# A change to a kernel

A Trainium2 kernel in raw Bass. Each change is traced through the code before it is run; then its result is given, and at the end why.

## The inputs

From the reference program:

~~~python
kernel_name = 'mk_gnn_resnorm_d4_gnn_r64_4387b3'
~~~

The reference program's inputs, by name, type and shape:

~~~text
x: float32 [100000, 32]
src: int32 [25000]
dst: int32 [25000]
edge_attr_10: float32 [25000, 10]
edge_attr_3: float32 [25000, 3]
edge_weight: float32 [25000]
L1_gnn_fc1_w1: float32 [10, 16]
L1_gnn_fc1_w2: float32 [16, 512]
L1_gnn_fc2_w1: float32 [10, 16]
L1_gnn_fc2_w2: float32 [16, 384]
L3_gnn_laplacian_lambda_max: float32 [1]
L3_gnn_cheb_W: float32 [32, 96]
L3_gnn_cheb_b: float32 [32]
L3_gnn_gat_Wsrc: float32 [32, 32]
L3_gnn_gat_bsrc: float32 [32]
L3_gnn_gat_Wdst: float32 [32, 32]
L3_gnn_gat_bdst: float32 [32]
L3_gnn_gat_attn: float32 [1, 1, 32]
L3_gnn_gat_bias: float32 [32]
~~~

## The kernel

This version passes the check below. Parts that the changes do not touch are left out, as marked.

~~~python
import concourse.bass as bass
from concourse import mybir
from contextlib import ExitStack
def gnn_resnorm_kernel(nc, x, dst_ext, src_idx, ea10_t, ea3, ew, w1cat, fc1_w2, fc2_w2, lam,
                       cheb_wt, cheb_b, wsrc_t, bsrc, wdst_t, bdst, attn, gat_bias, out):
    fp32, i32, u8 = mybir.dt.float32, mybir.dt.int32, mybir.dt.uint8
    ALU = mybir.AluOpType
    ACT = mybir.ActivationFunctionType
    AX = mybir.AxisListType.X
    N, F = x.shape
    P = 128
    K = src_idx.shape[1]
    EP = P * K
    KF = K * F
    NONE = 200000
    EPS = 1e-5
# ... lines 17 to 23 stand in the diff
    T1 = 7
    N1 = K // T1
    LC = 14
    LW = KF // LC
# ... lines 28 to 30 left out
    WC = W1C + W2C
    S3 = 3.0 ** 0.5
# ... lines 33 to 39 stand in the diff
    L1_LINKS = 14
    node_tab = nc.dram_tensor("node_tab", [N, 2], fp32).ap()
    deg_tab = nc.dram_tensor("deg_tab", [N, 1], fp32).ap()
# ... lines 43 to 49 stand in the diff
    ctx = ExitStack()
    with ctx:
        def sb(name, shape, dt=fp32):
            return ctx.enter_context(nc.sbuf_tensor(name, shape, dt))
        def sem(name):
            return ctx.enter_context(nc.semaphore(name))
        gates = sb("gates", [P, K, 8])
        XS, XD, G, A, B, C = (sb(n, [P, KF]) for n in ("XS", "XD", "G", "A", "B", "C"))
        mask_f = sb("mask_f", [P, KF + 4], u8)
        U = sb("U", [P, 3 * T1 * P])
        r3 = sb("r3", [P, K * 3])
        last = sb("last", [P, K])
# ... lines 62 to 64 left out
        live = sb("live", [P, K])
        norms = sb("norms", [P, 4, K])
        n3s, n3d, n2s, n2d = (norms[:, i, :] for i in range(4))
        n3live = sb("n3live", [P, K])
        cs1 = sb("cs1", [P, K])
        idx_last = sb("idx_last", [P, K], i32)
        ptr = sb("ptr", [P, K], i32)
        s1, s2, s3 = (sb(n, [P, K]) for n in ("s1", "s2", "s3"))
        ident = sb("ident", [P, P])
        M = sb("M", [P, P])
        MT = sb("MT", [P, P])
        cr = sb("cr", [P, F])
        flag = sb("flag", [1, 1], i32)
        tick = sb("tick", [P, 8])
        c_bias = sb("c_bias", [P, F])
        c_attn = sb("c_attn", [P, F])
        cols = sb("cols", [P, 8])
        cb, bs_c, bd_c, lam_c, nre, rm1, rm2, nre2 = (cols[:, i:i + 1] for i in range(8))
# ... lines 83 to 86 left out
        src_g, dst_g, add_to = (U[:, 1024 + K * i:1024 + K * (i + 1)].bitcast(i32) for i in range(3))
# ... lines 88 to 104 left out
        few_w, few_acc, few_row = (B[:, KCF * i:KCF * (i + 1)] for i in range(3))
        few_g, few_c0 = (C[:, KCF * i:KCF * (i + 1)] for i in range(2))
        few_mask = C[:, 2 * KCF:2 * KCF + KCF // 4].bitcast(u8)
        gt = gates[:].rearrange("p k w -> p (k w)")
        MF = gt[:, 0:P]
# ... lines 110 to 116 left out
        BD = [U[:, P * i:P * (i + 1)] for i in range(5)]
        Wa, Wb, Wc = (U[:, P * i:P * (i + 1)] for i in range(5, 8))
# ... lines 119 to 125 left out
        psC = ctx.enter_context(nc.psum_tensor("psC", [P, 512], fp32))
        def row(t):
            return t[:, 0:KF].rearrange("p (k f) -> p k f", f=F)
        def row_t(t):
            return t[:, 0:KF].rearrange("p (k f) -> p f k", f=F)
        def fm(t):
            return t[:, 0:KF].rearrange("p (f k) -> p f k", k=K)
        def over_f(s):
            return s.unsqueeze(2).broadcast_to([P, s.shape[1], F])
        def over_f_fm(s):
            return s.unsqueeze(1).broadcast_to([P, F, s.shape[1]])
# ... lines 137 to 162 left out
        ids_back = sem("ids_back")
        equal_ready = sem("equal_ready")
# ... lines 165 to 171 stand in the diff
        sums_used = sem("sums_used")
        ptr_ready = sem("ptr_ready")
        hist_done = sem("hist_done")
        xd_got = sem("xd_got")
        xs_got = sem("xs_got")
# ... lines 177 to 183 left out
        scan_done = sem("scan_done")
        carry_done = sem("carry_done")
        table_ready = sem("table_ready")
        table_stored = sem("table_stored")
        got = [sem(f"got{i}") for i in range(GC)]
        ticked = sem("ticked")
# ... lines 190 to 210 left out
        f_exit = sem("f_exit")
        f_put = sem("f_put")
        f_back = sem("f_back")
# ... lines 214 to 226 left out
        x3_ready = sem("x3_ready")
        x3_spilled = sem("x3_spilled")
        xd_free = sem("xd_free")
        x3_back = sem("x3_back")
        lin_in = sem("lin_in")
        lin_part = sem("lin_part")
        lin_mm = sem("lin_mm")
        lin_out = sem("lin_out")
        ex_in = sem("ex_in")
        ex_out = sem("ex_out")
        res_ready = sem("res_ready")
# ... lines 238 to 240 left out
        agg_v = agg_tab.rearrange("(p k) f -> p (k f)", p=P)
        sum_v = out_tab[0:N, :].rearrange("(p c r) f -> p c (r f)", p=NP, c=ND)
        node_v = deg_tab.rearrange("(p c r) w -> p c (r w)", p=NP, c=ND)
        DX = [B[0:NP, u * RC * F:(u + 1) * RC * F] for u in range(2)]
# ... lines 245 to 249 left out
        def _(sp):
# ... lines 251 to 265 left out
            sp.wait_ge(zeros_ready, 1)
            sp.dma_start(out_tab[0:N, :].rearrange("(p a r) f -> p a (r f)", p=NP, a=25),
# ... lines 268 to 274 stand in the diff
            def store_table(r):
                sp.wait_ge(table_ready, r + 1)
                sp.dma_start(agg_v, A[:]).then_inc(table_stored, 16)
# ... lines 278 to 281 left out
            with sp.If(few > 0):
                with sp.Fori(0, L0_ROUNDS - 1) as i:
# ... lines 284 to 295 stand in the diff
            for u in range(2):
                sp.dma_start(ea[u], ea10_t[:, u * T1 * P:(u + 1) * T1 * P]).then_inc(ea_in[u], 16)
            with sp.Fori(0, N1 // 2 - 1) as i:
                for u in range(2):
                    sp.wait_ge(hid_mm, i * 2 + u + 1)
                    sp.dma_start(ea[u], ea10_t[:, bass.ds((i * 2 + 2 + u) * (T1 * P), T1 * P)]).then_inc(ea_in[u], 16)
# ... lines 302 to 315 left out
            def dense_span(w):
                sp.wait_ge(dense_go, w + 1)
                t0, t1 = SPANS[w]
                for t in range(t0, min(t0 + 2, t1)):
                    load_dense(t)
                for t in range(t0, t1):
                    if t > t0:
                        sp.wait_ge(sums_used, t)
                    sp.dma_start(DS, sum_v[:, t, :]).then_inc(sums_in, 16)
                    if t > t0:
                        sp.wait_ge(dense_ready, t)
                        sp.dma_start(out_v[:, t - 1, :], DX[(t - 1) % 2]).then_inc(dense_stored[(t - 1) % 2], 16)
                        if t + 1 < t1:
                            sp.wait_ge(dense_stored[(t - 1) % 2], 16 * ((t - 1) // 2 + 1))
                            load_dense(t + 1)
                sp.wait_ge(dense_ready, t1)
# ... lines 332 to 343 stand in the diff
            for u in range(2):
                sp.wait_ge(dense_stored[u], 16 * (ND // 2))
        @block.gpsimd
        def _(pool):
            for j, (sm, n) in enumerate(((hist_mm, 2), (hid_ready, 1), (wts_ready, 1), (l1_used[0], 1),
                                         (l1_used[1], 1), (ticked, 1))):
                nc.gpsimd.memset(tick[:, j:j + 1], 0.0).then_inc(sm, n)
# ... lines 351 to 372 left out
            def gather(dst, table, idx, bound, k, w=F):
                return nc.gpsimd.indirect_dma_start(dst[:, k * w:(k + 1) * w], None, table,
                                                    bass.IndirectOffsetOnAxis(idx[:, k:k + 1], 0),
                                                    bounds_check=bound, oob_is_err=False)
# ... lines 377 to 386 left out
            for k in range(K):
# ... lines 388 to 396 stand in the diff
                    gather(G, agg_tab, ptr, EP - 1, k).then_inc(got[k // KG], 16)
            pool.wait_ge(mode_ready, 1)
            few = pool.value_load(flag[0:1, 0:1], min_val=0, max_val=1)
            with pool.If(few > 0):
# ... lines 401 to 406 left out
                for r in range(KC):
                    gather(few_g, x, f_src.bitcast(i32), N - 1, r).then_inc(f_x_got, 16)
                pool.wait_ge(f_seg_put, 16 * KC)
                for r in range(KC):
                    gather(f_pos, few_pos, f_ptr.bitcast(i32), EP - 1, r, 1).then_inc(f_pos_got, 16)
                pool.wait_ge(f_pos_ready, 1)
                for i in range(L0_ROUNDS - 1):
# ... lines 414 to 430 stand in the diff
                    pool.wait_ge(g_stored, i * 16 + 16)
# ... lines 432 to 447 stand in the diff
                nc.gpsimd.indirect_dma_start(out_tab, bass.IndirectOffsetOnAxis(add_to[:, k:k + 1], 0),
                                             C[:, k * F:(k + 1) * F], None, bounds_check=N + P - 1,
# ... lines 450 to 464 stand in the diff
            pe.wait_ge(iota_done, 7)
            for t in range(2):
                pe.wait_ge(bc_ready, t + 1)
                nc.tensor.matmul(psC[:, P * t:P * (t + 1)], bcm, ident[:], start=True, stop=True).then_inc(bc_done, 1)
            def carry(q, src, matrix, width=F):
                pe.wait_ge(scan_done, q + 1)
                rhs = fm(src)[:, :, K - 1] if matrix is M else fm(src)[:, :, 0]
                nc.tensor.matmul(psC[:, 0:F], matrix[:], rhs, start=True, stop=True).then_inc(carry_done, 1)
# ... lines 473 to 494 left out
            with pe.Fori(0, K) as k:
                pe.wait_ge(diag_ready, k + 1)
                nc.tensor.matmul(psC[:, 0:P], ones[:], diag[:], start=True, stop=True).then_inc(same_done, 1)
            pe.wait_ge(count_ready, 1)
            nc.tensor.matmul(psC[0:1, 0:P], f_one[:, 0:1], ident[:], start=True, stop=True).then_inc(count_done, 1)
            pe.wait_ge(mode_ready, 1)
            few = pe.value_load(flag[0:1, 0:1], min_val=0, max_val=1)
            with pe.If(few > 0):
                pe.wait_ge(f_first_ready, 1)
                nc.tensor.matmul(psC[:, 0:P], bcm, ident[:], start=True, stop=True).then_inc(f_first_done, 1)
                with pe.Fori(0, L0_ROUNDS - 1) as i:
# ... lines 506 to 516 stand in the diff
            with pe.Fori(0, N1 // 2) as i:
# ... lines 518 to 533 left out
            carry(4, C, M)
            carry(5, C, MT)
            with pe.Fori(0, K) as k:
                pe.wait_ge(diag_ready, k + (K + 1))
# ... lines 538 to 550 stand in the diff
                    for i, (t, w) in enumerate(pairs):
# ... lines 552 to 569 stand in the diff
            carry(q + 4, B, M)
        @block.scalar
        def _(act):
            nstd = [0]
            def sqrt(t):
# ... lines 575 to 585 stand in the diff
                    W = (B, C)[u][:, 0:T1 * WC].rearrange("p (t w) -> p t w", w=WC)
                    act.wait_ge(hid_mm, n + 1)
                    nc.scalar.activation(hid, psH[0:H, 0:T1 * P], ACT.Relu, scale=float(HIN) ** -0.5).then_inc(hid_ready, 1)
# ... lines 589 to 603 left out
            def dense_roots(w):
                for t in range(*SPANS[w]):
                    sqrt(s1[0:NP, 0:2 * RC])
                    sqrt(s1[0:NP, 0:RC])
# ... lines 608 to 636 stand in the diff
            steps = [0]
            loop = [None, 0, dve_step]
            def link(ins):
                steps[0] += 1
                ins.then_inc(loop[2], 1)
                n = steps[0]
                dve.wait_ge(loop[2], n if loop[0] is None else loop[0] * loop[1] + n)
            nstd = [0]
            def root(ins):
                ins.then_inc(var_ready, 1)
                nstd[0] += 1
                dve.wait_ge(std_ready, nstd[0])
# ... lines 649 to 698 left out
            def take_carry(q):
                dve.wait_ge(carry_done, q + 1)
                link(v.tensor_copy(cr[:], psC[:, 0:F]))
            def segment_sums(q, msg, acc, res):
                v.tensor_tensor_scan(acc[:], mask_f[:, 0:KF], msg[:], 0.0, ALU.mult, ALU.add).then_inc(scan_done, 1)
                dve.wait_ge(scan_done, q + 1)
                take_carry(q)
                for f in range(F):
                    o = v.scalar_tensor_tensor(row(res)[:, :, f], m_first[:], cr[:, f:f + 1], fm(acc)[:, f, :],
                                               ALU.mult, ALU.add)
                return o
            def spread(q, msg, acc):
                v.tensor_tensor_scan(acc[:, ::-1], mask_f[:, 1:KF + 1][:, ::-1], msg[:, ::-1], 0.0,
                                     ALU.mult, ALU.add).then_inc(scan_done, 1)
                dve.wait_ge(scan_done, q + 1)
                take_carry(q)
                for f in range(F):
# ... lines 716 to 730 stand in the diff
            link(v.tensor_tensor(s2[:], node_row[:, :, 0], last[:], ALU.mult))
            v.tensor_tensor_scan(s1[:, ::-1], mask_f[:, 1:K + 1][:, ::-1], s2[:, ::-1], 0.0,
                                 ALU.mult, ALU.add).then_inc(scan_done, 1)
            dve.wait_ge(scan_done, 2)
# ... lines 735 to 753 left out
            base = steps[0]
# ... lines 755 to 787 left out
            with dve.If(few > 0):
# ... lines 789 to 855 left out
                link(v.tensor_copy(f_place, f_place.bitcast(i32)))
                link(v.memset(f_pos, 0.0))
                v.memset(few_g, 0.0).then_inc(f_seg_ready, 1)
                link(v.tensor_scalar(f_cs1, f_deg, 1.0, None, ALU.max))
# ... lines 860 to 865 stand in the diff
                dve.wait_ge(f_x_got, 16 * KC)
                def f_fm(t):
                    return t.rearrange("p (f k) -> p f k", k=KC)
                def f_rt(t):
                    return t.rearrange("p (k f) -> p f k", f=F)
# ... lines 871 to 873 left out
                dve.wait_ge(f_pos_got, 16 * KC)
# ... lines 875 to 879 left out
                with dve.Fori(0, L0_ROUNDS - 1) as i:
# ... lines 881 to 889 left out
                    v.tensor_copy(cr[:, 0:1], cr[:, 0:1]).then_inc(f_table, 1)
                    for h in range(2):
                        ks = slice(h * KC // 2, (h + 1) * KC // 2)
                        dve.wait_ge(f_got[h], i * (8 * KC) + 8 * KC)
                        link(v.tensor_tensor(f_fm(few_w)[:, :, ks], f_rt(few_g)[:, :, ks],
                                             f_cs1[:, ks].unsqueeze(1).broadcast_to([P, F, KC // 2]), ALU.mult))
                        link(v.tensor_tensor(f_fm(few_w)[:, :, ks], f_fm(few_w)[:, :, ks], f_fm(few_c0)[:, :, ks],
                                             ALU.add))
# ... lines 898 to 906 stand in the diff
                root(v.memset(f_low, 1.0))
                dve.wait_ge(xs_got, 16 * K)
                link(v.tensor_tensor(fm(A), row_t(XS), over_f_fm(n3live[:]), ALU.mult))
                link(v.memset(G[:], 1.0))
                link(v.tensor_scalar(C[:], A[:], 0.1, None, ALU.mult))
                base = steps[0]
                PASS = 2 + 2 * GC
                with dve.Fori(0, L0_ROUNDS - 1) as i:
# ... lines 915 to 923 left out
                    v.tensor_copy(cr[:, 0:1], cr[:, 0:1]).then_inc(g_table, 1)
                    for c in range(GC):
                        dve.wait_ge(g_got[c], i * (16 * KG) + 16 * KG)
                        ks = slice(c * KG, (c + 1) * KG)
                        link(v.tensor_tensor(fm(A)[:, :, ks], row_t(G)[:, :, ks], over_f_fm(cs1[:, ks]), ALU.mult))
# ... lines 929 to 936 stand in the diff
            link(v.tensor_scalar(s1[:], s1[:], 0.9, None, ALU.mult))
            link(v.tensor_tensor(fm(C), row_t(A), over_f_fm(s1[:]), ALU.mult))
# ... lines 939 to 950 stand in the diff
            dve.wait_ge(deg_idx_ready, 2)
# ... lines 952 to 957 left out
            base = steps[0]
# ... lines 959 to 1028 left out
            segment_sums(4, B, C, A).then_inc(table_ready, 1)
            dve.wait_ge(table_ready, 2)
            link(v.tensor_tensor(fm(B), row_t(A), over_f_fm(last[:]), ALU.mult))
# ... lines 1032 to 1043 stand in the diff
            with dve.Fori(0, K) as k:
                loop[0], loop[1] = k, 0
                v.tensor_scalar(diag[:], ident[:], srcf[:, bass.ds(k, 1)], None, ALU.mult).then_inc(diag_ready, 1)
                dve.wait_ge(same_done, k + (K + 1))
                v.tensor_scalar(bcq, psC[:, 0:P], srcf[:, bass.ds(k, 1)], None, ALU.is_equal).then_inc(equal_ready, 1)
# ... lines 1049 to 1054 stand in the diff
            z1, z4 = s1[0:NP, 0:RC], s1[0:NP, RC:2 * RC]
            z2, z3 = s2[0:NP, 0:RC], s3[0:NP, 0:RC]
            def wide(z):
                return z.unsqueeze(2).broadcast_to([NP, RC, F])
            def dense_span(w):
                v.tensor_copy(cr[:, 0:1], c_bias[:, 0:1]).then_inc(dense_go, 1)
                for t in range(*SPANS[w]):
                    X = DX[t % 2].rearrange("p (r f) -> p r f", f=F)
                    deg = DN[t % 2]
                    def centre():
                        link(v.tensor_reduce(z1, X, AX, ALU.add))
                        link(v.tensor_scalar(z1, z1, -1.0 / F, None, ALU.mult))
                        link(v.tensor_tensor(X, X, wide(z1), ALU.add))
                    def squares():
                        link(v.tensor_tensor(Q, X, X, ALU.mult))
                        link(v.tensor_reduce(z2, Q, AX, ALU.add))
                    dve.wait_ge(x_in[t % 2], 32 * (t // 2 + 1))
                    centre()
                    squares()
                    link(v.tensor_scalar(z2, z2, 1.0 / F, None, ALU.mult))
                    link(v.tensor_scalar(z1, z2, 1.21, EPS, ALU.mult, ALU.add))
                    link(v.reciprocal(z1, z1))
                    link(v.tensor_scalar(z1, z1, 1.21, None, ALU.mult))
                    link(v.tensor_tensor(z2, z2, z1, ALU.mult))
                    link(v.tensor_scalar(z3, z2, EPS, None, ALU.add))
                    link(v.reciprocal(z3, z3))
                    link(v.tensor_tensor(z1, z1, z3, ALU.mult))
                    link(v.tensor_scalar(z4, deg, 1.0, None, ALU.add))
                    link(v.reciprocal(z4, z4))
                    root(v.tensor_scalar(z3, z4, 1.0, None, ALU.add))
                    link(v.tensor_tensor(z1, z1, z3, ALU.mult))
                    link(v.tensor_tensor(X, X, wide(z1), ALU.mult))
                    dve.wait_ge(sums_in, 16 * (t + 1))
                    link(v.tensor_tensor(S, S, wide(z4), ALU.mult))
                    v.tensor_tensor(X, X, S, ALU.add).then_inc(sums_used, 1)
                    dve.wait_ge(sums_used, t + 1)
                    for layer in (2, 3):
                        centre()
                        squares()
                        root(v.tensor_scalar(z1, z2, 1.0 / F, EPS, ALU.mult, ALU.add))
                        link(v.reciprocal(z1, z1))
                        o = v.tensor_tensor(X, X, wide(z1), ALU.mult)
                        if layer == 2:
                            link(o)
                            link(v.tensor_tensor(X, X, c_bias[0:NP, :].unsqueeze(1).broadcast_to([NP, RC, F]), ALU.add))
                    o.then_inc(dense_ready, 1)
                    dve.wait_ge(dense_ready, t + 1)
            def dense_out(w):
# ... lines 1103 to 1145 stand in the diff
                    link(v.scalar_tensor_tensor(B[:, cs], XS[:, cs], rm1, B[:, cs], ALU.mult, ALU.add))
                    link(v.tensor_tensor(fm(A)[:, :, ks], row_t(B)[:, :, ks], over_f_fm(n3s[:, ks]), ALU.mult))
                segment_sums(q + 1, A, C, A).then_inc(table_ready, 1)
                dve.wait_ge(table_ready, r + 2)
                link(v.transpose(C[:], XS[:]))
# ... lines 1151 to 1191 stand in the diff
            v.tensor_copy(A[:, 0:P], s2[:, K - 1:K].broadcast_to([P, P])).then_inc(scan_done, 1)
            link(v.tensor_scalar(A[:, P:2 * P], MT[:], BIG, -BIG, ALU.mult, ALU.add))
            dve.wait_ge(carry_done, q + 2)
# ... lines 1195 to 1200 left out
            v.tensor_tensor_scan(s1[:, ::-1], mask_f[:, 1:K + 1][:, ::-1], s2[:, ::-1], 0.0,
                                 ALU.mult, ALU.add).then_inc(scan_done, 1)
            dve.wait_ge(scan_done, q + 3)
            fix(q + 2, m_last)
            v.tensor_tensor(s2[:], s3[:], s1[:], ALU.subtract).then_inc(ex_in, 1)
            dve.wait_ge(ex_out, 1)
            v.tensor_tensor_scan(s1[:], msk, s2[:], 0.0, ALU.mult, ALU.add).then_inc(scan_done, 1)
            dve.wait_ge(scan_done, q + 4)
            fix(q + 3, m_first)
            link(v.tensor_scalar(s1[:], s1[:], 1e-6, None, ALU.max))
# ... lines 1211 to 1221 stand in the diff
    import numpy as np
    import concourse.bacc as bacc
    from concourse.bass_utils import run_bass_kernel_spmd
    P, E = 128, src.shape[0]
    K = -(-E // P)
# ... lines 1227 to 1262 left out
~~~

## The check

Each version is built for the chip and then run in the instruction-level simulator with its race detector on. The run must end, and the outputs must be finite and agree with the reference within bounds. A version can fail by a data race, a semaphore race, a deadlock, NaN or inf, wrong values, a read of memory that it has not written, or a refusal by the build. The simulator fills memory that was never written with NaN and refuses most reads of bytes that still belong to an earlier tile.

## Change 1, to the kernel above

~~~diff
--- before.py
+++ after.py
@@ -17,7 +17,7 @@
     BIG = 1e30
     NP, NR = 125, N // 125
     ND = 10
-    SPANS = ((0, 3), (3, 4), (4, 6), (6, 8), (8, 10))
+    SPANS = ((0, 4), (4, 6), (6, 8), (8, 10))
     RC = NR // ND
     GC = 7
     KG = K // GC
@@ -33,7 +33,8 @@
     L0_ROUNDS = 10
     KC = 64
     FEW_MAX = KC
-    XS_FILL = -(-K // (L0_ROUNDS - 1))
+    XS_FIRST = 56
+    XS_FILL = -(-(K - XS_FIRST) // (L0_ROUNDS - 1))
     EC = P * KC
     KCF = KC * F
     PACK = 32768
@@ -43,7 +44,6 @@
     out_tab = nc.dram_tensor("out_tab", [N + P, F], fp32).ap()
     few_tab = nc.dram_tensor("few_tab", [EC, F], fp32).ap()
     few_pos = nc.dram_tensor("few_pos", [EP, 1], fp32).ap()
-    few_out = nc.dram_tensor("few_out", [EP, F], fp32).ap()
     ids_tab = nc.dram_tensor("ids_tab", [P, 4 * K], fp32).ap()
     agg_tab = nc.dram_tensor("agg_tab", [EP, F], fp32).ap()
     x3_tab = nc.dram_tensor("x3_tab", [P, KF], fp32).ap()
@@ -165,7 +165,7 @@
         merged_mm = sem("merged_mm")
         merged_ready = sem("merged_ready")
         added = sem("added")
-        out_s_got = sem("out_s_got")
+        out_s_got = [sem(f"out_s_got{i}") for i in range(GC)]
         out_d_got = sem("out_d_got")
         dense_go = sem("dense_go")
         sums_in = sem("sums_in")
@@ -268,7 +268,7 @@
                          zeros[0:NP, :].unsqueeze(1).broadcast_to([NP, 25, 1024])).then_inc(out_zeroed, 16)
             sp.dma_start(out_tab[N:N + P, :], zeros[:, 0:F]).then_inc(out_zeroed, 16)
             sp.dma_start(few_pos.rearrange("(p k) o -> p (k o)", p=P), zeros[:, 0:K]).then_inc(few_zeroed, 16)
-            sp.dma_start(few_out.rearrange("(p a r) f -> p a (r f)", p=P, a=7),
+            sp.dma_start(agg_tab.rearrange("(p a r) f -> p a (r f)", p=P, a=7),
                          zeros[:, 0:KF // 7].unsqueeze(1).broadcast_to([P, 7, KF // 7])).then_inc(few_zeroed, 16)
             sp.wait_ge(stage_ready, 1)
             sp.dma_start(deg_tab.rearrange("(p c) w -> p (c w)", p=NP), stage).then_inc(deg_stored, 16)
@@ -284,12 +284,12 @@
                     sp.wait_ge(f_table, i + 1)
                     sp.dma_start(few_tab.rearrange("(p k) f -> p (k f)", p=P), few_row).then_inc(f_stored, 16)
                 sp.wait_ge(f_put, 16 * KC)
-                sp.dma_start(G[:], few_out.rearrange("(p k) f -> p (k f)", p=P)).then_inc(f_back, 16)
+                sp.dma_start(A[:], agg_v).then_inc(f_back, 16)
             with sp.Else():
                 with sp.Fori(0, L0_ROUNDS - 1) as i:
                     sp.wait_ge(g_table, i + 1)
                     sp.dma_start(agg_v, A[:]).then_inc(g_stored, 16)
-            store_table(0)
+                store_table(0)
             sp.wait_ge(w2_free, 1)
             sp.dma_start(w2_sb[0:H // 2, 0:W1C], fc1_w2).then_inc(s_w2, 16)
             sp.dma_start(w2_sb[H // 2:H, W1C:WC], fc2_w2).then_inc(s_w2, 16)
@@ -332,12 +332,12 @@
                 sp.dma_start(out_v[:, t1 - 1, :], DX[(t1 - 1) % 2]).then_inc(dense_stored[(t1 - 1) % 2], 16)
             sp.wait_ge(added, 16 * K)
             dense_span(0)
+            sp.wait_ge(x3_ready, 1)
+            sp.dma_start(x3_tab, XD[:]).then_inc(x3_spilled, 16)
             for r in range(4):
                 store_table(2 + r)
-                if r == 0:
-                    sp.wait_ge(x3_ready, 1)
-                    sp.dma_start(x3_tab, XD[:]).then_inc(x3_spilled, 16)
-                dense_span(1 + r)
+                if 1 + r < len(SPANS):
+                    dense_span(1 + r)
             sp.wait_ge(xd_free, 1)
             sp.dma_start(XD[:], x3_tab).then_inc(x3_back, 16)
             sp.wait_ge(res_stored, 16 * K)
@@ -388,9 +388,11 @@
                 gather(node_s, node_tab, src_g, N - 1, k, 2).then_inc(node_s_got, 16)
             for k in range(K):
                 gather(XD, x, dst_g, N - 1, k).then_inc(xd_got, 16)
+            for k in range(XS_FIRST):
+                gather(XS, x, src_g, N - 1, k).then_inc(xs_got, 16)
             pool.wait_ge(ptr_ready, 1)
-            def gather_round(r):
-                pool.wait_ge(ticked, r + L0_ROUNDS)
+            def gather_round(r, ticks):
+                pool.wait_ge(ticked, r + ticks)
                 pool.wait_ge(table_stored, r * 16 + 16)
                 nc.gpsimd.tensor_tensor(tick[:, 5:6], ident[:, 0:1], ident[:, 0:1], ALU.add).then_inc(ticked, 1)
                 for k in range(K):
@@ -414,17 +416,19 @@
                     pool.wait_ge(f_stored, i * 16 + 16)
                     for r in range(KC):
                         gather(few_g, few_tab, f_pos.bitcast(i32), EC - 1, r).then_inc(f_got[2 * r // KC], 16)
-                    for k in range(XS_FILL * i, min(K, XS_FILL * (i + 1))):
+                    for k in range(XS_FIRST + XS_FILL * i, min(K, XS_FIRST + XS_FILL * (i + 1))):
                         gather(XS, x, src_g, N - 1, k).then_inc(xs_got, 16)
                 pool.wait_ge(ticked, 1)
                 nc.gpsimd.memset(tick[:, 5:6], 0.0).then_inc(ticked, L0_ROUNDS - 1)
                 pool.wait_ge(f_exit, 1)
                 for r in range(KC):
-                    nc.gpsimd.indirect_dma_start(few_out, bass.IndirectOffsetOnAxis(f_edge.bitcast(i32)[:, r:r + 1], 0),
+                    nc.gpsimd.indirect_dma_start(agg_tab, bass.IndirectOffsetOnAxis(f_seg.bitcast(i32)[:, r:r + 1], 0),
                                                  few_row[:, r * F:(r + 1) * F], None, bounds_check=EP - 1,
                                                  oob_is_err=False).then_inc(f_put, 16)
+                pool.wait_ge(f_put, 16 * KC)
+                nc.gpsimd.memset(tick[:, 6:7], 0.0).then_inc(table_stored, 16)
             with pool.Else():
-                for k in range(K):
+                for k in range(XS_FIRST, K):
                     gather(XS, x, src_g, N - 1, k).then_inc(xs_got, 16)
                 with pool.Fori(0, L0_ROUNDS - 1) as i:
                     pool.wait_ge(ticked, i + 1)
@@ -432,16 +436,17 @@
                     nc.gpsimd.tensor_tensor(tick[:, 5:6], ident[:, 0:1], ident[:, 0:1], ALU.add).then_inc(ticked, 1)
                     for k in range(K):
                         gather(G, agg_tab, ptr, EP - 1, k).then_inc(g_got[k // KG], 16)
-            gather_round(0)
+            gather_round(0, L0_ROUNDS)
             pool.wait_ge(deg_stored, 16)
             pool.wait_ge(deg_idx_ready, 2)
             for n2, idx in ((n2d, s1), (n2s, s2)):
                 for k in range(K):
                     gather(n2, deg_tab, idx[:].bitcast(i32), N - 1, k, 1).then_inc(deg_got, 16)
-            gather_round(1)
+            pool.wait_ge(table_stored, 32)
             pool.wait_ge(ids_back, 16)
             pool.wait_ge(out_zeroed, 32)
             for k in range(K):
+                gather(G, agg_tab, ptr, EP - 1, k).then_inc(got[k // KG], 16)
                 pool.wait_ge(merged_ready, k + 1)
                 if k:
                     pool.wait_ge(added, 16 * k)
@@ -450,15 +455,17 @@
                                              oob_is_err=True, compute_op=ALU.add).then_inc(added, 16)
             pool.wait_ge(added, 16 * K)
             for k in range(K):
-                gather(G, out_tab, src_g, N - 1, k).then_inc(out_s_got, 16)
+                gather(C, out_tab, dst_g, N - 1, k).then_inc(out_d_got, 16)
+            pool.wait_ge(dense_go, 1)
             for k in range(K):
-                gather(C, out_tab, dst_g, N - 1, k).then_inc(out_d_got, 16)
+                gather(G, out_tab, src_g, N - 1, k).then_inc(out_s_got[k // KG], 16)
             with pool.Fori(2, 6) as r:
-                gather_round(r)
+                gather_round(r, L0_ROUNDS - 1)
             for u in range(2):
                 pool.wait_ge(dense_stored[u], 16 * (ND // 2))
-            pool.wait_ge(res_ready, 1)
             for k in range(K):
+                if k % KG == 0:
+                    pool.wait_ge(res_ready, k // KG + 1)
                 scatter(out, A, idx_last, k).then_inc(res_stored, 16)
         @block.tensor
         def _(pe):
@@ -506,11 +513,14 @@
                     pe.wait_ge(f_scan, i + 1)
                     nc.tensor.matmul(psC[:, 0:F], MF, few_acc.rearrange("p (f k) -> p f k", k=KC)[:, :, KC - 1],
                                      start=True, stop=True).then_inc(f_carry, 1)
+                pe.wait_ge(scan_done, 3)
+                nc.tensor.matmul(psC[:, 0:F], MF, few_acc.rearrange("p (f k) -> p f k", k=KC)[:, :, KC - 1],
+                                 start=True, stop=True).then_inc(carry_done, 1)
             with pe.Else():
                 with pe.Fori(0, L0_ROUNDS - 1) as i:
                     pe.wait_ge(g_scan, i + 1)
                     nc.tensor.matmul(psC[:, 0:F], M[:], fm(B)[:, :, K - 1], start=True, stop=True).then_inc(g_carry, 1)
-            carry(2, B, M)
+                carry(2, B, M)
             carry(3, B, MT)
             pe.wait_ge(s_small, 16 * 18)
             pe.wait_ge(s_w2, 32)
@@ -538,13 +548,10 @@
                 nc.tensor.matmul(psC[:, 0:P], ones[:], diag[:], start=True, stop=True).then_inc(same_done, 1)
                 pe.wait_ge(equal_ready, k + 1)
                 nc.tensor.matmul(psC[:, P:P + F], B[:, 0:P], A[:, bass.ds(k * F, F)], start=True, stop=True).then_inc(merged_mm, 1)
-            def linear(n, pairs, parts=None):
-                if parts is None:
-                    pe.wait_ge(lin_in, n - n // 4 + 1)
-                for c in range(LC):
-                    g = n * LC + c
-                    if parts is not None and c % (LC // GC) == 0:
-                        pe.wait_ge(lin_part, parts + c // (LC // GC) + 1)
+            taken = [0]
+            def linear(pairs, chunks=range(LC)):
+                for c in chunks:
+                    g = taken[0]
                     if g >= 4:
                         pe.wait_ge(lin_out, g - 3)
                     o = psW[:, (g // 2) % 2, 512 * (g % 2):512 * (g % 2) + LW]
@@ -552,18 +559,29 @@
                         mm = nc.tensor.matmul(o, w, t[:, c * LW:(c + 1) * LW], start=(i == 0),
                                               stop=(i == len(pairs) - 1))
                     mm.then_inc(lin_mm, 1)
+                    taken[0] += 1
             for layer in range(2):
                 q = 6 + 2 * layer
                 carry(q, B, M)
-                linear(4 * layer, [(C, Wa), (A, Wb)])
+                pe.wait_ge(lin_in, 3 * layer + 1)
+                linear([(C, Wa), (A, Wb)])
                 carry(q + 1, C, M)
-                linear(4 * layer + 1, [(C, Wa), (XS, Wb)])
-                linear(4 * layer + 2, [(C, Wc), (XD, ident[:])])
-                linear(4 * layer + 3, [(C, Wc), (XS, ident[:])], parts=layer * GC)
-            linear(8, [(C, BD[3])])
-            linear(9, [(C, BD[4])])
+                pe.wait_ge(lin_in, 3 * layer + 2)
+                linear([(C, Wa), (XS, Wb)])
+                pe.wait_ge(lin_in, 3 * layer + 3)
+                linear([(C, Wc), (XD, ident[:])])
+                if layer == 1:
+                    pe.wait_ge(lin_out, taken[0])
+                    linear([(B, BD[4])])
+                    carry(10, XD, MT)
+                for g in range(GC):
+                    pe.wait_ge(lin_part, layer * GC + g + 1)
+                    cc = range(LC // GC * g, LC // GC * (g + 1))
+                    linear([(C, Wc), (XS, ident[:])], cc)
+                    if layer == 1:
+                        pe.wait_ge(lin_out, taken[0])
+                        linear([(B, BD[3])], cc)
             q = 10
-            carry(q, B, MT)
             carry1(q + 1, ident[:], A[:, 0:P])
             carry1(q + 2, s1[:, 0:1], MT[:])
             carry1(q + 3, s1[:, K - 1:K], M[:])
@@ -575,11 +593,14 @@
                 act.wait_ge(var_ready, nstd[0] + 1)
                 nc.scalar.activation(t, t, ACT.Sqrt).then_inc(std_ready, 1)
                 nstd[0] += 1
+            def sqrt_groups():
+                for g in range(GC):
+                    sqrt(s2[:, g * KG:(g + 1) * KG])
             sqrt(s2[:])
             sqrt(norms[:, 0:2, :].rearrange("p a k -> p (a k)"))
             sqrt(f_low)
             sqrt(s2[:])
-            sqrt(s2[:])
+            sqrt_groups()
             with act.Fori(0, N1 // 2) as i:
                 for u in range(2):
                     n = i * 2 + u
@@ -608,29 +629,36 @@
                     sqrt(s1[0:NP, 0:RC])
             dense_roots(0)
             sqrt(s2[:])
-            sqrt(s2[:])
-            def take(n, dst, func, bias=None):
-                for c in range(LC):
-                    g = n * LC + c
+            sqrt_groups()
+            taken = [0]
+            def take(dst, func, bias=None, chunks=range(LC)):
+                for c in chunks:
+                    g = taken[0]
                     act.wait_ge(lin_mm, g + 1)
                     o = psW[:, (g // 2) % 2, 512 * (g % 2):512 * (g % 2) + LW]
                     if bias is None:
                         nc.scalar.activation(dst[:, c * LW:(c + 1) * LW], o, func).then_inc(lin_out, 1)
                     else:
                         nc.scalar.activation(dst[:, c * LW:(c + 1) * LW], o, func, bias=bias).then_inc(lin_out, 1)
+                    taken[0] += 1
             act.wait_ge(x3_spilled, 16)
             for layer in range(2):
-                take(4 * layer, XD, ACT.Identity, cb)
+                take(XD, ACT.Identity, cb)
                 dense_roots(1 + 2 * layer)
-                take(4 * layer + 1, XS, ACT.Identity, cb)
-                take(4 * layer + 2, B, ACT.Relu)
-                dense_roots(2 + 2 * layer)
-                take(4 * layer + 3, B, ACT.Relu)
-            take(8, B, ACT.Identity, bs_c)
-            take(9, B, ACT.Identity, bd_c)
+                take(XS, ACT.Identity, cb)
+                take(B, ACT.Relu)
+                if layer == 0:
+                    dense_roots(2)
+                else:
+                    take(C, ACT.Identity, bd_c)
+                for g in range(GC):
+                    cc = range(LC // GC * g, LC // GC * (g + 1))
+                    take(B, ACT.Relu, chunks=cc)
+                    if layer == 1:
+                        take(A, ACT.Identity, bs_c, chunks=cc)
             act.wait_ge(ex_in, 1)
             nc.scalar.activation(s2[:], s2[:], ACT.Exp).then_inc(ex_out, 1)
-            sqrt(s2[:])
+            sqrt_groups()
         @block.vector
         def _(dve):
             v = nc.vector
@@ -716,15 +744,18 @@
                     o = v.scalar_tensor_tensor(fm(acc)[:, f, :], m_last[:], cr[:, f:f + 1], fm(acc)[:, f, :],
                                                ALU.mult, ALU.add)
                 link(o)
-            def layernorm(X, Q):
-                link(v.tensor_reduce(s1[:], row(X), AX, ALU.add))
-                link(v.tensor_scalar(s1[:], s1[:], -1.0 / F, None, ALU.mult))
-                link(v.tensor_tensor(row(X), row(X), over_f(s1[:]), ALU.add))
-                link(v.tensor_tensor(row(Q), row(X), row(X), ALU.mult))
-                link(v.tensor_reduce(s2[:], row(Q), AX, ALU.add))
-                root(v.tensor_scalar(s2[:], s2[:], 1.0 / F, EPS, ALU.mult, ALU.add))
-                link(v.reciprocal(s2[:], s2[:]))
-                return v.tensor_tensor(row(X), row(X), over_f(s2[:]), ALU.mult)
+            def group(g):
+                return slice(g * KG, (g + 1) * KG), slice(g * KG * F, (g + 1) * KG * F)
+            def layernorm(X, Q, ks=slice(0, K)):
+                x, q = row(X)[:, ks, :], row(Q)[:, ks, :]
+                link(v.tensor_reduce(s1[:, ks], x, AX, ALU.add))
+                link(v.tensor_scalar(s1[:, ks], s1[:, ks], -1.0 / F, None, ALU.mult))
+                link(v.tensor_tensor(x, x, over_f(s1[:, ks]), ALU.add))
+                link(v.tensor_tensor(q, x, x, ALU.mult))
+                link(v.tensor_reduce(s2[:, ks], q, AX, ALU.add))
+                root(v.tensor_scalar(s2[:, ks], s2[:, ks], 1.0 / F, EPS, ALU.mult, ALU.add))
+                link(v.reciprocal(s2[:, ks], s2[:, ks]))
+                return v.tensor_tensor(x, x, over_f(s2[:, ks]), ALU.mult)
             def gathered(r, c=GC - 1):
                 for g in range(c + 1) if c == GC - 1 else [c]:
                     dve.wait_ge(got[g], r * (16 * KG) + 16 * KG)
@@ -860,6 +891,7 @@
                 link(v.reciprocal(f_cs1, f_cs1))
                 link(v.tensor_tensor(f_cs1, f_cs1, f_live, ALU.mult))
                 link(v.tensor_scalar(f_cs1, f_cs1, 0.9, None, ALU.mult))
+                link(v.memset(G[:], 0.0))
                 root(v.tensor_scalar(f_low, f_deg, 1.0, None, ALU.max))
                 link(v.reciprocal(f_low, f_low))
                 link(v.tensor_tensor(f_low, f_low, f_live, ALU.mult))
@@ -898,9 +930,15 @@
                 assert steps[0] == f_base + F_PASS, steps[0] - f_base
                 loop[0] = None
                 steps[0] = f_base + F_PASS * (L0_ROUNDS - 1)
-                v.tensor_copy(f_rt(few_row), f_fm(few_w)).then_inc(f_exit, 1)
+                v.tensor_tensor_scan(few_acc, few_mask, few_w, 0.0, ALU.mult, ALU.add).then_inc(scan_done, 1)
+                dve.wait_ge(scan_done, 3)
+                take_carry(2)
+                link(v.tensor_tensor(few_row.rearrange("p (k f) -> p k f", f=F),
+                                     f_m1.unsqueeze(2).broadcast_to([P, KC, F]),
+                                     cr[:].unsqueeze(1).broadcast_to([P, KC, F]), ALU.mult))
+                v.tensor_tensor(f_rt(few_row), f_rt(few_row), f_fm(few_acc), ALU.add).then_inc(f_exit, 1)
                 dve.wait_ge(f_back, 16)
-                link(v.tensor_copy(fm(A), row_t(G)))
+                v.tensor_copy(cr[:, 0:1], cr[:, 0:1]).then_inc(table_ready, 1)
             with dve.Else():
                 steps[0], loop[2] = 0, g_step
                 nstd[0] -= 1
@@ -929,8 +967,9 @@
                         link(v.tensor_tensor(fm(A)[:, :, ks], fm(A)[:, :, ks], fm(C)[:, :, ks], ALU.add))
                 assert steps[0] == base + PASS
                 loop[0] = None
+                steps[0] = base + PASS * (L0_ROUNDS - 1)
+                segment_sums(2, A, B, A).then_inc(table_ready, 1)
             steps[0], loop[2] = after, dve_step
-            segment_sums(2, A, B, A).then_inc(table_ready, 1)
             dve.wait_ge(table_ready, 1)
             dve.wait_ge(xd_got, 16 * K)
             link(v.tensor_tensor(s1[:], n3d, last[:], ALU.mult))
@@ -939,12 +978,14 @@
             spread(3, C, B)
             link(v.scalar_tensor_tensor(row_t(XD), row_t(XD), 1.1, fm(B), ALU.mult, ALU.add))
             link(layernorm(XD, C))
-            gathered(0)
-            link(v.tensor_scalar(s1[:], n3live[:], 0.9, None, ALU.mult))
-            link(v.tensor_tensor(row(C), row(G), over_f(s1[:]), ALU.mult))
             dve.wait_ge(xs_got, 16 * K)
-            link(v.scalar_tensor_tensor(XS[:], XS[:], 1.1, C[:], ALU.mult, ALU.add))
-            link(layernorm(XS, C))
+            for g in range(GC):
+                ks, cs = group(g)
+                gathered(0, g)
+                link(v.scalar_tensor_tensor(row(G)[:, ks, :], row(G)[:, ks, :], 0.9, over_f(n3live[:, ks]),
+                                            ALU.mult, ALU.mult))
+                link(v.scalar_tensor_tensor(XS[:, cs], XS[:, cs], 1.1, G[:, cs], ALU.mult, ALU.add))
+                link(layernorm(XS, C, ks))
             dve.wait_ge(ids_stored, 16)
             v.tensor_copy(s1[:].bitcast(i32), dst_g).then_inc(deg_idx_ready, 1)
             v.tensor_copy(s2[:].bitcast(i32), src_g).then_inc(deg_idx_ready, 1)
@@ -1032,12 +1073,10 @@
             spread(5, B, C)
             link(v.tensor_tensor(row_t(XD), row_t(XD), fm(C), ALU.add))
             link(layernorm(XD, B))
-            gathered(1)
-            link(v.tensor_tensor(row(C), row(G), over_f(live[:]), ALU.mult))
             dve.wait_ge(ids_back, 16)
             link(v.tensor_scalar(s1[:], srcf, float(N), None, ALU.is_lt))
             link(v.tensor_tensor(s1[:], s1[:], n2d, ALU.mult))
-            link(v.tensor_tensor(XS[:], XS[:], C[:], ALU.add))
+            dve.wait_ge(table_stored, 32)
             link(v.tensor_tensor(row(A), row(XD), over_f(s1[:]), ALU.mult))
             base = steps[0]
             bcq = B[:, 0:P]
@@ -1049,6 +1088,9 @@
                 dve.wait_ge(merged_mm, k + 1)
                 v.tensor_copy(C[:, bass.ds(k * F, F)], psC[:, P:P + F]).then_inc(merged_ready, 1)
             loop[0] = None
+            gathered(1)
+            link(v.tensor_tensor(row(B), row(G), over_f(live[:]), ALU.mult))
+            link(v.tensor_tensor(XS[:], XS[:], B[:], ALU.add))
             link(layernorm(XS, B))
             Q = DQ.rearrange("p (r f) -> p r f", f=F)
             S = DS.rearrange("p (r f) -> p r f", f=F)
@@ -1103,43 +1145,44 @@
                 t1 = SPANS[w][1]
                 for u in range(2):
                     dve.wait_ge(dense_stored[u], 16 * ((t1 + 1 - u) // 2))
-            def own_row(X, T, own, n, got_sm):
-                link(v.tensor_tensor(row(T), row(X), over_f(n), ALU.mult))
-                dve.wait_ge(got_sm, 16 * K)
-                link(v.tensor_tensor(T[:], T[:], own[:], ALU.add))
-                link(v.tensor_tensor(row(T), row(T), over_f(n), ALU.mult))
-                link(v.tensor_tensor(X[:], X[:], T[:], ALU.add))
-                return layernorm(X, T)
+            def own_row(X, T, own, n, ks, cs):
+                link(v.tensor_tensor(row(T)[:, ks, :], row(X)[:, ks, :], over_f(n[:, ks]), ALU.mult))
+                link(v.tensor_tensor(T[:, cs], T[:, cs], own[:, cs], ALU.add))
+                link(v.tensor_tensor(row(T)[:, ks, :], row(T)[:, ks, :], over_f(n[:, ks]), ALU.mult))
+                link(v.tensor_tensor(X[:, cs], X[:, cs], T[:, cs], ALU.add))
+                return layernorm(X, T, ks)
             dense_span(0)
             dense_out(0)
-            link(own_row(XS, A, G, n2s, out_s_got))
+            dve.wait_ge(out_d_got, 16 * K)
+            own_row(XD, B, C, n2d, slice(0, K), slice(0, KF)).then_inc(x3_ready, 1)
+            dve.wait_ge(x3_ready, 1)
+            for g in range(GC):
+                ks, cs = group(g)
+                dve.wait_ge(out_s_got[g], 16 * KG)
+                link(own_row(XS, B, G, n2s, ks, cs))
+                link(v.tensor_tensor(fm(A)[:, :, ks], row_t(XS)[:, :, ks], over_f_fm(n3s[:, ks]), ALU.mult))
             dve.wait_ge(s_wts, 16 * 20)
             link(v.tensor_tensor(Wa, BD[0], BD[2], ALU.subtract))
             link(v.scalar_tensor_tensor(Wb, BD[2], rm2, BD[1], ALU.mult, ALU.add))
             link(v.tensor_scalar(Wc, BD[2], nre2, None, ALU.mult))
-            link(v.tensor_tensor(fm(A), row_t(XS), over_f_fm(n3s), ALU.mult))
             for layer in range(2):
                 r = 2 + 2 * layer
                 q = 6 + 2 * layer
-                n = 4 * layer
+                n = 4 * LC * layer
                 m = 3 * layer
                 segment_sums(q, A, B, A).then_inc(table_ready, 1)
                 dve.wait_ge(table_ready, r + 1)
-                if layer == 0:
-                    own_row(XD, B, C, n2d, out_d_got).then_inc(x3_ready, 1)
-                    dve.wait_ge(x3_ready, 1)
                 link(v.scalar_tensor_tensor(row(B), row(A), nre, over_f(n3d), ALU.mult, ALU.mult))
                 link(v.scalar_tensor_tensor(B[:], XD[:], rm1, B[:], ALU.mult, ALU.add))
                 link(v.transpose(C[:], XD[:]))
                 dve.wait_ge(table_stored, 16 * (r + 1))
                 v.transpose(A[:], B[:]).then_inc(lin_in, 1)
                 dve.wait_ge(lin_in, m + 1)
-                dve.wait_ge(lin_out, LC * (n + 1))
+                dve.wait_ge(lin_out, n + LC)
                 dense_span(1 + 2 * layer)
                 dense_out(1 + 2 * layer)
                 for g in range(GC):
-                    ks = slice(g * KG, (g + 1) * KG)
-                    cs = slice(g * KG * F, (g + 1) * KG * F)
+                    ks, cs = group(g)
                     gathered(r, g)
                     link(v.scalar_tensor_tensor(row(B)[:, ks, :], row(G)[:, ks, :], nre, over_f(n3live[:, ks]),
                                                 ALU.mult, ALU.mult))
@@ -1151,41 +1194,46 @@
                 v.transpose(XS[:], B[:]).then_inc(lin_in, 1)
                 dve.wait_ge(lin_in, m + 2)
                 link(v.tensor_tensor(row(B), row(A), over_f(n3d), ALU.mult))
-                dve.wait_ge(lin_out, LC * (n + 2))
+                dve.wait_ge(lin_out, n + 2 * LC)
                 v.transpose(C[:], B[:]).then_inc(lin_in, 1)
                 dve.wait_ge(lin_in, m + 3)
-                dve.wait_ge(lin_out, LC * (n + 3))
-                link(v.transpose(XD[:], B[:]))
-                dve.wait_ge(table_stored, 16 * (r + 2))
-                dense_span(2 + 2 * layer)
-                dense_out(2 + 2 * layer)
+                dve.wait_ge(lin_out, n + 3 * LC)
+                if layer == 0:
+                    link(v.transpose(XD[:], B[:]))
+                    dve.wait_ge(table_stored, 16 * (r + 2))
+                    dense_span(2)
+                    dense_out(2)
+                else:
+                    dve.wait_ge(lin_out, n + 4 * LC)
+                    link(v.transpose(XD[:], C[:]))
+                    dve.wait_ge(table_stored, 16 * (r + 2))
+                    link(v.tensor_tensor(fm(A), row_t(XD), over_f_fm(last[:]), ALU.mult))
+                    spread(10, A, XD)
                 for g in range(GC + 1):
                     if g < GC:
-                        ks = slice(g * KG, (g + 1) * KG)
-                        cs = slice(g * KG * F, (g + 1) * KG * F)
+                        ks, cs = group(g)
                         gathered(r + 1, g)
                         link(v.tensor_tensor(row(G)[:, ks, :], row(G)[:, ks, :], over_f(n3live[:, ks]), ALU.mult))
                         v.transpose(C[:, cs], G[:, cs]).then_inc(lin_part, 1)
-                    if g:
-                        ks = slice((g - 1) * KG, g * KG)
-                        cs = slice((g - 1) * KG * F, g * KG * F)
-                        dve.wait_ge(lin_out, LC * (n + 3) + LC // GC * g)
+                    if g and layer == 0:
+                        ks, cs = group(g - 1)
+                        dve.wait_ge(lin_out, n + 3 * LC + LC // GC * g)
                         link(v.transpose(XS[:, cs], B[:, cs]))
-                        if layer == 0:
-                            link(v.tensor_tensor(fm(A)[:, :, ks], row_t(XS)[:, :, ks], over_f_fm(n3s[:, ks]),
-                                                 ALU.mult))
-            for n, X in ((8, XS), (9, XD)):
-                v.transpose(C[:], X[:]).then_inc(lin_in, 1)
-                dve.wait_ge(lin_out, LC * (n + 1))
-                link(v.transpose(X[:], B[:]))
+                        link(v.tensor_tensor(fm(A)[:, :, ks], row_t(XS)[:, :, ks], over_f_fm(n3s[:, ks]), ALU.mult))
+                    if g and layer == 1:
+                        ks, cs = group(g - 1)
+                        dve.wait_ge(lin_out, n + 4 * LC + 2 * (LC // GC) * g)
+                        e = fm(XD)[:, :, ks]
+                        link(v.transpose(XS[:, cs], A[:, cs]))
+                        link(v.tensor_tensor(e, e, row_t(XS)[:, :, ks], ALU.add))
+                        link(v.scalar_tensor_tensor(e, e, 0.2, e, ALU.mult, ALU.max))
+                        link(v.tensor_tensor(e, e, c_attn[:].unsqueeze(2).broadcast_to([P, F, KG]), ALU.mult))
+                        o = v.tensor_reduce(s3[:, ks], e.rearrange("p f k -> p k f"), AX, ALU.add)
+                        if g < GC:
+                            link(o)
+            o.then_inc(xd_free, 1)
+            dve.wait_ge(xd_free, 1)
             q = 10
-            link(v.tensor_tensor(fm(A), row_t(XD), over_f_fm(last[:]), ALU.mult))
-            spread(q, A, B)
-            link(v.tensor_tensor(row_t(XD), row_t(XS), fm(B), ALU.add))
-            link(v.scalar_tensor_tensor(XD[:], XD[:], 0.2, XD[:], ALU.mult, ALU.max))
-            v.tensor_tensor(row(A), row(XD), c_attn[:].unsqueeze(1).broadcast_to([P, K, F]), ALU.mult).then_inc(xd_free, 1)
-            dve.wait_ge(xd_free, 1)
-            link(v.tensor_reduce(s3[:], row(A), AX, ALU.add))
             msk = mask_f[:, 0:K]
             link(v.tensor_scalar(s1[:], msk, BIG, -BIG, ALU.mult, ALU.add))
             link(v.tensor_tensor_scan(s2[:], s1[:], s3[:], -BIG, ALU.add, ALU.max))
@@ -1211,11 +1259,14 @@
             link(v.reciprocal(s3[:], s1[:]))
             link(v.tensor_tensor(fm(A), row_t(XS), over_f_fm(s2[:]), ALU.mult))
             link(segment_sums(q + 4, A, B, A))
-            link(v.tensor_tensor(row(A), row(A), over_f(s3[:]), ALU.mult))
-            link(v.tensor_tensor(row(A), row(A), c_bias[:].unsqueeze(1).broadcast_to([P, K, F]), ALU.add))
             dve.wait_ge(x3_back, 16)
-            link(v.tensor_tensor(A[:], A[:], XD[:], ALU.add))
-            layernorm(A, C).then_inc(res_ready, 1)
+            for g in range(GC):
+                ks, cs = group(g)
+                a = row(A)[:, ks, :]
+                link(v.tensor_tensor(a, a, over_f(s3[:, ks]), ALU.mult))
+                link(v.tensor_tensor(a, a, c_bias[:].unsqueeze(1).broadcast_to([P, KG, F]), ALU.add))
+                link(v.tensor_tensor(A[:, cs], A[:, cs], XD[:, cs], ALU.add))
+                layernorm(A, C, ks).then_inc(res_ready, 1)
 def kernel(x, src, dst, edge_attr_10, edge_attr_3, edge_weight, L1_gnn_fc1_w1, L1_gnn_fc1_w2, L1_gnn_fc2_w1,
            L1_gnn_fc2_w2, L3_gnn_laplacian_lambda_max, L3_gnn_cheb_W, L3_gnn_cheb_b, L3_gnn_gat_Wsrc,
            L3_gnn_gat_bsrc, L3_gnn_gat_Wdst, L3_gnn_gat_bdst, L3_gnn_gat_attn, L3_gnn_gat_bias):
~~~

### Trace

1. Hunks in order.
- SPANS goes from five to four spans.
- XS_FIRST=56 is new and XS_FILL is recomputed.
- `few_out` is dropped; its zeroing and scatter move to `agg_tab`.
- `out_s_got` becomes GC semaphores.
- SP: `A[:] <- agg_v` in If, `store_table(0)` only in Else, the x3 spill after span 0, and three later spans.
- Pool: early XS gathers, `gather_round(r, ticks)`, a memset raising `table_stored`, round 1 gathers inside the scatter loop, C gathered before G, grouped `res_ready`.
- PE: carry 2 per branch, `linear` with a running count, the BD products merged into layer 1.
- ACT: `sqrt_groups`, and `take` with a running count writing XD, XS, B, C and A.
- DVE: grouped layernorms, compact segment sums, a G memset, a different own_row order, a grouped attention tail.

2. Sizes. `few_w, few_acc, few_row` fit in B, so K >= 3·64 = 192. K=196 and F=32 fit the divisions: LW=448, KG=28, group width 896 = 2·LW. XS_FILL = ceil(140/9) = 16. Trip 0 takes k 56..71 and trip 8 takes 184..195, so XS is covered once. Else runs 56..195, also complete.

3. Ticks. Initially `ticked`=1; the If branch adds 9, giving 10, and nine Else trips give the same. Round 0 waits 10 and makes 11. Round 1 no longer ticks, so r=2 waits 2+9=11, r=3 waits 12, r=5 waits 14. These counts agree.

4. Can `table_stored` be met by the wrong increment in the If branch? Pool waits `f_put, 16 * KC`, then memsets with +16. SP's table 1 needs `table_ready` 2, and DVE reaches that only after `gathered(0)`, which needs Pool's round 0 after the memset. So 16 precedes 32. The Trainium skill asks for the full DMA count, and the f_put wait has it. Table 1's write to `agg_tab` also follows SP's read into A through f_back and table_ready.

5. Does the compact result land on the right row? Old code spread messages by `f_edge` and summed on the full grid. New code scans `few_acc`, PE multiplies by MF after `scan_done` 3, DVE forms `f_m1*cr + few_acc`, and Pool scatters at `f_seg`. Since f_seg_put precedes the gather of few_pos by `f_ptr`, f_seg appears to be the segment key that ptr addresses. A then returns in row layout, as segment_sums writes it. The definition and storage of f_seg are left out; whether it survives the rounds cannot be read here.

6. Zeroing. In If, Pool's wait on few_zeroed would be in the left-out 401 to 406. In Else, SP's `sp.dma_start(agg_v, A[:])` has no printed wait on few_zeroed although both write `agg_tab`; same-queue DMAs are not ordered by the Trainium skill's DMA page. Whether an omitted line waits is not visible, and only inputs taking Else meet this. The name r64 and the compact branch suggest, without proof, that the drawn input takes If.

7. Early XS gathers. The 56 gathers follow the XD gathers and now precede `ptr_ready`. Any scratch in XS at that time would race; the allocation of `zeros` and the f_ names is left out. XS was already written during the compact rounds, so state live there is elsewhere. The printed views `few_w` to `few_mask`, `MF` and `BD` lie in B, C, gates and U. This stays a residual risk, as does `memset(G[:], 0.0)`. G's next gather is ordered after it through f_exit, f_put and table_stored.

8. Else link counts. `steps[0] = base + PASS * (L0_ROUNDS - 1)` restores the real value of g_step after nine passes, so the links inside `segment_sums(2,...)` wait correctly. Scan and carry 3 are raised once in either branch.

9. Merge loop. G gathers start after `table_stored` 32; DVE's last G read precedes table_ready 2. DVE now waits `table_stored, 32` itself before writing A, replacing what gathered(1) gave. B as target of `row(G)*live` follows merged_mm of all K, so PE has finished with bcq.

10. Output gathers. C is gathered after `added` = 16·K, so its scatters are done. G waits `dense_go` 1, which follows DVE's linked read of G into B. own_row for XD uses B after dense_out(0): t1=4 gives 32 on both dense_stored, matching tiles 0,2 and 1,3. ACT's order is dense_roots(0), one sqrt, then seven; DVE does XD, then the XS groups. Equal.

11. Spans: SP does table 2, span 1, table 3, span 2, table 4, span 3, table 5. DVE calls spans 1 and 2 in layer 0 and 3 in layer 1, and ACT has roots 1, 2, 3. x3_ready is raised before table_ready 3, so SP's moved wait cannot cycle.

12. Linear counts. With LC=14, layer 0 uses 56 chunks. Layer 1 starts at 56; after three passes `taken`=98, and PE waits lin_out 98 before `B, BD[4]`. ACT puts those into C; DVE waits 56+56=112. lin_in waits are 1,2,3 and 4,5,6, raised at m+1..m+3.

13. Does ACT's write of C cross a PE read? The `(C, Wc), (XD, ident)` products all precede the BD[4] matmuls in PE order, and the skill says matmuls complete in order. DVE rewrites C only after `link(v.transpose(XD[:], C[:]))`. Closed.

14. Carry 10: A is written after table_stored 96; the scan goes into XD, whose PE reads ended at lin_out 98. scan_done 11 frees `carry(10, XD, MT)`, before the group loop in both programs. No cycle.

15. Groups in layer 1: PE does two relu chunks, waits for them, then two BD[3] chunks. DVE waits 112+4g: 116 first, 128 at g=4, 140 last. ACT writes A only after lin_part, so after the spread's read. XS columns are overwritten after PE's read. `e = fm(XD)[:, :, ks]` is f-by-k, as is `row_t(XS)`; bias, leaky slope and attn are preserved, and reduction is over f.

16. Tail: the last reduce raises xd_free and DVE waits it, so s3 is complete and SP may reload XD. Scans 12 to 15 follow. Each res_ready covers 28 columns of A; DVE then touches other columns. Seven sqrts match seven roots.

17. Weighing: every printed count and order agrees. The riskiest new access is the scatter into `agg_tab` with its readback, closed by `sp.wait_ge(f_put, 16 * KC)` and, for round 0, by `pool.wait_ge(f_put, 16 * KC)`; the Else zeroing order and the storage of XS, G and f_seg rest on omitted lines. A pass is the forecast, with a data race as the main alternative.

Verdict before the run: it passes the check (chance of passing: 72 in 100).

### Result

The version passed the check.

## Why change 1 passed

A near version produced NaN or inf:

~~~text
NonfiniteError: G has 36480 nan elements, 31.808035714285715%
~~~

From that version to this one:

~~~diff
--- before.py
+++ after.py
@@ -892,4 +892,5 @@
                 link(v.tensor_tensor(f_cs1, f_cs1, f_live, ALU.mult))
                 link(v.tensor_scalar(f_cs1, f_cs1, 0.9, None, ALU.mult))
+                link(v.memset(G[:], 0.0))
                 root(v.tensor_scalar(f_low, f_deg, 1.0, None, ALU.max))
                 link(v.reciprocal(f_low, f_low))
~~~

The change could most easily have broken at G in the compact branch. Before it, `sp.dma_start(G[:], few_out...)` filled all of G, and few_out had been zero-filled. Now the readback goes to `A[:]`, so that fill is gone. The next writer is round 0: `gather(G, agg_tab, ptr, EP - 1, k)`, with `bounds_check=bound, oob_is_err=False`. Likely, slots whose index is out of bounds stay unwritten. DVE then reads whole groups, `row(G)[:, ks, :], 0.9, over_f(n3live[:, ks])`, and a zero factor does not remove NaN.

The added `link(v.memset(G[:], 0.0))` writes all of G. It precedes `f_exit` on DVE; Pool waits for f_exit and f_put before round 0, so it cannot overwrite gathered rows. Else keeps its own `link(v.memset(G[:], 1.0))`.

The near version differs only by this memset. Its message gives 36480 NaN, 31.808%, of 114688 elements: 128 × 896, one group of 28 × 32 columns. So only part of the group is NaN, which fits skipped gathers.

The deciding rule, that never-written memory is filled with NaN, comes from the check; the skipped rows are inferred from the code and message.

On a chip. No chip run of this version is shown, and a pass in the simulator leaves that open.

The trace in hindsight. Step 1 only listed the memset; the deciding place was examined only in step 7, which gave the right order for the memset, "through f_exit, f_put and table_stored", but left it "a residual risk". It never asked why G needs a fill, nor linked it to the lost DMA of few_out into G, so the chief risk was not closed.

The near version's NaN appears when only the If branch's memset is missing, so that run took If; this settles step 6's guess. The Else zeroing and step 8's Else counts are therefore not shown by that run. The storage of f_seg (step 5) and scratch in XS (step 7) rested on left-out lines; the pass shows no fault there in the simulator. K=196 and F=32 in step 2 were inferred and agree with the 114688 elements.

To carry over. When a change redirects a DMA that filled a whole buffer, check whether later indirect gathers with `oob_is_err=False` relied on that fill, since a skipped slot that was never written holds the simulator's NaN fill, and a zero mask does not remove it.
